# A change to a kernel

A Trainium2 kernel in raw Bass. Each change is traced through the code before it is run; then its result is given, and at the end why.

## The inputs

From the reference program:

~~~python
kernel_name = 'mk_xattn_seq_d1_seqx_r4_088bf2'
_drawn_inputs = setup_inputs
def setup_inputs(seed: int=0):
    np.random.seed(seed)
    _w = jnp.asarray
    def _rec_inputs():
        import jax
        import jax.numpy as jnp
        _rk = jax.random.key(seed)
        x = -0.000719 + 1.001 * jax.random.normal(jax.random.fold_in(_rk, 1), (8, 112, 320), jnp.float32)
        _lenS = 112 - jax.random.randint(jax.random.fold_in(_rk, 7), (8,), 0, max(1, 112 // 4) + 1, jnp.int32)
        _lenS2 = 375 - jax.random.randint(jax.random.fold_in(_rk, 8), (8,), 0, max(1, 375 // 4) + 1, jnp.int32)
        _ctx_2048P = jax.random.normal(jax.random.fold_in(_rk, 11), (8, 16, 512), jnp.float32)
        _ctx_2048c = jax.random.dirichlet(jax.random.fold_in(_rk, 511), 0.3 * jnp.ones((16,), jnp.float32), (8, 375))
        _ctx_2048t = jnp.einsum('bsk,bkd->bsd', _ctx_2048c, _ctx_2048P)
        _ctx_2048t = _ctx_2048t * jax.lax.rsqrt(jnp.mean(jnp.square(_ctx_2048t)) + 1e-12) * 0.953939
        ctx_2048 = 0.00257118 + 0.99863 * (_ctx_2048t + 0.3 * jax.random.normal(jax.random.fold_in(_rk, 611), (8, 375, 512), jnp.float32))
        fside_S_0 = jax.random.uniform(jax.random.fold_in(_rk, 12), (112,), jnp.float32, 0.0, 0.999706)
        return (x, ctx_2048, fside_S_0)
    x, ctx_2048, fside_S_0 = _rec_inputs()
    def _L0_xattn_setup():
        import jax, jax.numpy as jnp
        import numpy as np
        HEADS = 20
        NUM_TOKENS = 4
        IP_SCALE = 1.0
        SEM_SCALE = 0.5
        RESCALE = 1.0
        EPS = 1e-12
        def _l2norm(x, axis=-1):
            n = jnp.sqrt(jnp.sum(x * x, axis=axis, keepdims=True))
            return x / jnp.maximum(n, EPS)
        key = jax.random.key(seed)
        ks = jax.random.split(key, 10)
        B, S, C = (2, 256, 320)
        T, E = (81, 512)
        inp = {'hidden_states': jax.random.normal(ks[0], (B, S, C), jnp.float32), 'encoder_hidden_states': jax.random.normal(ks[1], (B, T, E), jnp.float32), 'spatial_mask': jax.random.uniform(ks[2], (S,), jnp.float32), 'W_q': jax.random.normal(ks[3], (C, C), jnp.float32) * C ** (-0.5), 'W_k': jax.random.normal(ks[4], (E, C), jnp.float32) * E ** (-0.5), 'W_v': jax.random.normal(ks[5], (E, C), jnp.float32) * E ** (-0.5), 'W_k_ip': jax.random.normal(ks[6], (E, C), jnp.float32) * E ** (-0.5), 'W_v_ip': jax.random.normal(ks[7], (E, C), jnp.float32) * E ** (-0.5), 'W_out': jax.random.normal(ks[8], (C, C), jnp.float32) * C ** (-0.5), 'b_out': jnp.zeros((C,), jnp.float32)}
        return inp
    _L0_xattn_all = _L0_xattn_setup()
    _L0_xattn_in = {k: v for k, v in _L0_xattn_all.items() if k in ('W_q', 'W_k', 'W_v', 'W_k_ip', 'W_v_ip', 'W_out', 'b_out')}
    del _L0_xattn_all
    return {'x': x, 'ctx_2048': ctx_2048, 'fside_S_0': fside_S_0, 'L0_xattn_W_q': _L0_xattn_in['W_q'], 'L0_xattn_W_k': _L0_xattn_in['W_k'], 'L0_xattn_W_v': _L0_xattn_in['W_v'], 'L0_xattn_W_k_ip': _L0_xattn_in['W_k_ip'], 'L0_xattn_W_v_ip': _L0_xattn_in['W_v_ip'], 'L0_xattn_W_out': _L0_xattn_in['W_out'], 'L0_xattn_b_out': _L0_xattn_in['b_out']}
def setup_inputs(seed=0):
    import zlib
    import numpy as np
    out = dict(_drawn_inputs(seed))
    spreads = {'L0_xattn_b_out': (0.0, 0.1)}
    factors = {}
    for name, (base, spread) in spreads.items():
        noise = np.random.default_rng([zlib.crc32(name.encode()), seed]).standard_normal(out[name].shape)
        drawn = base * np.exp(spread * noise) if base else spread * noise
        out[name] = jnp.asarray(drawn.astype(out[name].dtype))
    for name, factor in factors.items():
        out[name] = (out[name] * factor).astype(out[name].dtype)
    return out
~~~

## The kernel

This version passes the check below. Parts that the changes do not touch are left out, as marked.

~~~python
import numpy as np
import concourse.bass as bass
from concourse import mybir
from contextlib import ExitStack
B, S, C, E = 8, 112, 320, 512
NTOK, NIP = 375, 4
T = NTOK - NIP
H, D = 20, 16
NG = 5
TP = 384
KW = T + 1
KH = KW // 2
KT = 2 * TP
IP0 = KW
EPS = 1e-12
NP = NTOK + 1
MV = 22
ROWS = (128, 128, T - 256)
CW = (128, 128, 64)
GOFF = (0, 384, 640)
STACK = ((0, 3), (1, 2), (2, 1))
FILLS = 17
FIRST, REST = 2, 6
HH = 10
K0 = (len(STACK) + 6) * 16
WARM = 15
KQ = (len(STACK) + 6) * 16
def kq(b):
    return KQ * (b // 3) + (16 * len(STACK) if b % 3 == 0 else KQ + 16)
def spread(core, *others):
    keyed = []
    for w, units in enumerate((core,) + others):
        keyed += [((k + 0.5) / len(units), w, u) for k, u in enumerate(units)]
    return [u for _, _, u in sorted(keyed, key=lambda t: (t[0], t[1]))]
def flat(units):
    return [v for u in units for v in (u if isinstance(u, list) else [u])]
ROUNDS = ("S0 K0 m g m K1 S1 m v S2 m G0 m",
          "S0 m g m K2 m S1 v m S2 G1 m",
          "S0 m T0 T1 g m r0 G2 m S1 m pw v S2 m V0",
          "Kr S0 r1 m g m V1 m S1 m m v r2 S2 mT z V2",
          "p E g pT v cT S0 S1 o S2")
EARLY = ("K0 S0 m g m S1 K1 S2 m m m",
         "S0 m g m S1 K2 m S2 v m m",
         "S0 m g m S1 m v S2 V0 m m",
         "Kr S0 m g m V1 m S1 m m v S2 mT V2",
         "E g2 g1 S0 g0 S1 v S2")
LATE = "p S0 g2 g1 pT g0 S1 v cT S2 o"
LAST = ("S0 g2 S1 g1 g0 S2 v T0 T1",
        "S0 r0 pw g2 S1 g1 g0 S2 v",
        "S0 r1 g2 S1 g1 r2 g0 S2 v",
        "S0 z g2 S1 g1 p g0 S2 v pT T0'",
        "g2 cT r0' pw' g1 o g0 r1' v vW r2' z' p'")
def master_schedule():
    def split(b):
        return [("E", b, 0), ("El", b, 0), ("E", b, 1), ("El", b, 1)]
    qs = [[("q", c, n) for c in range(3)] for n in range(2)]
    order = [("w", 0)] + split(0) + qs[0]
    order += [("K", 0, c) for c in range(3)] + [("Kr", 0), ("w", 1)] + qs[1] + [("kip", c) for c in range(3)] + [("vip",)] + split(1)
    order += [("G", 0, i) for i in range(3)] + [("K", 1, c) for c in range(3)] + [("Kr", 1)]
    side = [("V", 0, 0), ("V", 0, 1), ("V", 0, 2)] + [("qip", b) for b in range(B)]
    side = spread(side, [("max", 0, h) for h in range(H)])
    cut = side.index(("qip", 3))
    order += side[:cut] + split(2) + side[cut:]
    order += [("mT", 0), ("G", 1, 0), ("G", 1, 1), ("St", 0, 0), ("G", 1, 2), ("St", 0, 1), ("St", 0, 2)]
    for b in range(B):
        n, f = b + 1, b - 1
        maxes = iter([("max", n, h) for h in range(H)])
        for r, words in enumerate(LAST if n == B else ROUNDS if b else EARLY):
            g = NG * b + r
            unit = {"S0": ("St", g + 1, 0), "S1": ("St", g + 1, 1), "S2": ("St", g + 1, 2)} if g + 1 < NG * B else {}
            if g:
                unit.update({"v": ("pv", g - 1)})
            if n < B:
                unit.update({"V0": ("V", n, 0), "V1": ("V", n, 1), "V2": ("V", n, 2), "mT": ("mT", n)})
            if b and n < B:
                unit.update({"G0": ("G", n, 0), "G1": ("G", n, 1), "G2": ("G", n, 2)})
            if n + 1 < B:
                unit.update({"K0": ("K", n + 1, 0), "K1": ("K", n + 1, 1), "K2": ("K", n + 1, 2), "Kr": ("Kr", n + 1)})
            if b:
                unit.update({"T0": ("T", f, 0), "T1": ("T", f, 1), "pw": ("pw", f, 0), "r0": ("r", f, 0, 0), "r1": ("r", f, 0, 1),
                             "r2": ("r", f, 0, 2), "z": ("z", f, 0), "p": ("p", f, 0), "pT": ("pT", f), "cT": ("cT", f),
                             "o": ("o", f)})
            if n == B:
                unit.update({"vW": ("vW", b)})
                unit.update({"T0'": ("T", b, 0), "pw'": ("pw", b, 0), "r0'": ("r", b, 0, 0), "r1'": ("r", b, 0, 1),
                             "r2'": ("r", b, 0, 2), "z'": ("z", b, 0), "p'": ("p", b, 0)})
            if b in (B - 3, B - 2) and r == NG - 1:
                words = LATE
            for w in words.split():
                if w == "g":
                    order += [("gram", g, j) for j in (2, 1, 0)]
                elif w in ("g2", "g1", "g0"):
                    order.append(("gram", g, int(w[1])))
                elif w == "m":
                    order += [u for u in [next(maxes, None)] if u and n < B]
                elif w == "E":
                    order += split(b + 3) if b + 3 < B else []
                elif w in unit:
                    order.append(unit[w])
    b = B - 1
    order += [("pv", NG * B - 1), ("T", b, 1), ("vWo", b), ("end", 0), ("pw", b, 1), ("cT", b), ("ot", b), ("end", 1), ("z", b, 1), ("end", 2)]
    order += [("pT", b), ("o", b)]
    return order
def behind(order):
    out, held = [], []
    for u in order:
        if u[0] in ("K", "G") and u[1] >= 2:
            out, held = out + held, [u]
        else:
            out.append(u)
            if u[0] in ("max", "gram", "mT", "o"):
                out, held = out + held, []
    return out + held
RING = ("K", "G", "V", "T", "pT", "cT", "o", "max", "mT")
NR = 3
PRO = ("q", "kip", "vip", "qip")
def heads(b, i):
    return slice(0, H) if b < B - 1 else (slice(0, 12), slice(12, H))[i]
def build(nc, xT, xr, ctxT, ctxip, mask, wq, wk, wv, wkip, wvip, wout, bout, ident_d, hm_q, hm_v, krow, out):
    f32, bf16 = mybir.dt.float32, mybir.dt.bfloat16
    ALU = mybir.AluOpType
    ACT = mybir.ActivationFunctionType
    AX = mybir.AxisListType
    order = master_schedule()
    seq = {u: n for n, u in enumerate([u for u in order if u[0] in RING])}
    posp = {u: n for n, u in enumerate([u for u in order if u[0] in PRO])}
    kd = nc.dram_tensor("kd", [2, 3, C, TP], bf16, kind="Internal").ap()
    qd = nc.dram_tensor("qd", [2, 3, 4, C, S], bf16, kind="Internal").ap()
    vd = nc.dram_tensor("vd", [B, NIP, C], f32, kind="Internal").ap()
    ctx = ExitStack()
    with ctx:
        def sb(name, shape, dt=f32):
            return ctx.enter_context(nc.sbuf_tensor(name, shape, dt))
        def sem(name):
            return ctx.enter_context(nc.semaphore(name))
# ... lines 136 to 155 left out
        ET_IP = sb("ET_IP", [128, 4, B * NIP])
# ... lines 157 to 163 left out
        ident = sb("ident", [128, 128])
# ... lines 165 to 171 left out
        OT = [sb(f"OT{i}", [128, NG, S]) for i in range(2)]
        R = sb("R", [S, H, 32])
# ... lines 174 to 181 left out
        tn = sb("tn", [S, H, D])
        pTs = sb("pTs", [H * NIP, S])
        cTs = sb("cTs", [128, 3, S])
# ... lines 185 to 193 left out
        vr = [vx[0:H * NIP, C * i:C * i + C] for i in range(2)]
# ... lines 195 to 203 left out
        P = [ctx.enter_context(nc.psum_tensor(f"P{i}", [128, 512], f32)) for i in range(2)]
        Y = [ctx.enter_context(nc.psum_tensor(f"Y{i}", [128, 512], f32)) for i in range(2)]
        O = ctx.enter_context(nc.psum_tensor("O", [128, 512], f32))
        PR = [ctx.enter_context(nc.psum_tensor(f"PR{i}", [128, 512], f32)) for i in range(NR)]
# ... lines 208 to 236 left out
        s_xr = [sem(f"s_xr{i}") for i in range(2)]
        s_ring = sem("s_ring")
        s_free = [sem(f"s_free{i}") for i in range(NR)]
        s_kh = sem("s_kh")
        s_kres = sem("s_kres")
# ... lines 242 to 244 left out
        s_ms = sem("s_ms")
        s_mr = [sem(f"s_mr{i}") for i in range(2)]
        s_st = sem("s_st")
        s_exp = sem("s_exp")
        s_er = sem("s_er")
        s_gram = sem("s_gram")
        s_P = sem("s_P")
        s_S = sem("s_S")
        s_o = sem("s_o")
        s_pv = sem("s_pv")
        s_ot = sem("s_ot")
        s_R = sem("s_R")
        s_sd = sem("s_sd")
        s_clamp = sem("s_clamp")
        s_rd = sem("s_rd")
        s_tn = sem("s_tn")
        s_nip = sem("s_nip")
        s_zs = sem("s_zs")
        s_zx = sem("s_zx")
        s_z = sem("s_z")
        s_ze = sem("s_ze")
        s_zr = sem("s_zr")
        s_pl = sem("s_pl")
        s_p = sem("s_p")
        s_pTs = sem("s_pTs")
        s_cTs = sem("s_cTs")
        s_vp = sem("s_vp")
        s_va = sem("s_va")
        s_xb = sem("s_xb")
        s_fin = sem("s_fin")
        s_out = [sem(f"s_out{i}") for i in range(2)]
        s_d = sem("s_d")
        s_a = sem("s_a")
        def transposed(b, n):
            cut = 3 if b == B - 1 else 4
            return (0, cut) if n == 0 else (cut, NG)
        def filled(eng, u):
            eng.wait_ge(s_ring, seq[u] + 1)
        def freed(eng, n):
            eng.wait_ge(s_free[n % NR], n // NR + 1)
        block = ctx.enter_context(nc.Block())
        def written(b):
            return 64 * b
        def q_written(eng, halves=2):
            for n in range(halves):
                eng.wait_ge(s_qw[n], 16 * 3)
        @block.sync
        def _(sp):
            def load_q(b):
                o = 0
                arrived = s_kr[b % 3] if b else s_k0
                for i, n in STACK:
                    for _ in range(n):
                        sp.dma_start(qst[b % 3][o:o + D, :, :].rearrange("d h s -> d (h s)"),
                                     qd[b // 4, i, b % 4].rearrange("(d h) s -> d (h s)", d=D)).then_inc(arrived, 16)
                        o += D
            def load_k(b):
                o = 0
                for i, n in STACK:
                    sp.dma_start(kst[b % 3][o:o + D * n, :, :].rearrange("d h t -> d (h t)"),
                                 kd[b % 2, 0:n].rearrange("j (d h) t -> (j d) (h t)", d=D)).then_inc(s_kr[b % 3], 16)
                    o += D * n
            def load_k_first():
                for hs, arrived in ((slice(0, HH), s_k0), (slice(HH, H), s_kr[0])):
                    o = 0
                    for i, n in STACK:
                        sp.dma_start(kst[0][o:o + D * n, hs, :],
                                     kd[0, 0:n].rearrange("j (d h) t -> (j d) h t", d=D)[:, hs, :]).then_inc(arrived, 16)
                        o += D * n
            def load_e(b):
                if b < B:
                    filled(sp, ("K", b - 1, 2))
                    sp.dma_start(et[:, :, :], ctxT[b]).then_inc(s_et, 16)
            def load_x(n):
                for c in range(3):
                    sp.dma_start(xT_s[0:CW[c], c, 448 * n:448 * n + 448],
                                 xT[128 * c:128 * c + CW[c], 448 * n:448 * n + 448]).then_inc(s_x[n], 16)
            load_x(0)
            sp.dma_start(wk_s, wk.rearrange("(c p) n -> p c n", p=128)).then_inc(s_wk, 16)
            sp.dma_start(et[:, :, :], ctxT[0]).then_inc(s_et, 16)
            load_x(1)
            ip = [(ET_IP[:, :, :], ctxip), (hq[:, :, :], hm_q), (wkip_s, wkip.rearrange("(c p) n -> p c n", p=128)),
                  (wvip_s, wvip.rearrange("(c p) n -> p c n", p=128))]
            first = [(kst[0][96:99, :, :], krow.rearrange("r (h t) -> r h t", h=H)), (ident[:, :], ident_d)]
            rest = [(hv[:, :], hm_v), (mask_s[:, :], mask), (bias[:, :], bout.partition_broadcast(S))]
            rest += [(wo_s[0:CW[c], c, :], wout[128 * c:128 * c + CW[c], :]) for c in range(3)]
            assert len(first) == FIRST and len(rest) == REST
            for u in order:
                if u[0] == "q":
                    c, n, w = u[1], u[2], CW[u[1]]
# ... lines 335 to 357 left out
                elif u[0] == "K" and u[2] == 2:
# ... lines 359 to 361 left out
                    if b >= 2:
                        sp.wait_ge(s_kr[(b - 2) % 3], kq(b - 2))
                        if b == 2:
                            sp.wait_ge(s_k0, K0)
                    for c in range(2):
                        sp.dma_start(kd[b % 2, :, 128 * c:128 * c + 128, :].rearrange("j p t -> p j t"),
# ... lines 368 to 371 left out
                if u[0] == "Kr":
# ... lines 373 to 377 left out
                    if b >= 3:
                        sp.wait_ge(s_st, 3 * NG * (b - 2))
                        filled(sp, ("max", b - 3, H - 1))
                    if b == 1:
# ... lines 382 to 397 left out
                if u[0] == "St" and u[1] % NG == 1 and u[2] == 0 and u[1] // NG < B - 2:
                    b = u[1] // NG + 2
                    if b > 2:
                        sp.wait_ge(s_st, 3 * NG * (b - 2))
                        filled(sp, ("max", b - 3, H - 1))
                    load_q(b)
                if u[0] == "St" and u[1] % NG == 0 and u[2] == 0:
# ... lines 405 to 407 left out
                    if b >= 2:
                        filled(sp, ("cT", b - 2))
                    sp.dma_start(vr[b % 2], vd[b].unsqueeze(0).broadcast_to([H, NIP, C])).then_inc(s_vr[b % 2], 16)
                    if b >= 2:
                        sp.wait_ge(s_fin, b - 1)
# ... lines 413 to 423 left out
        def _(pool):
            fills = [0]
            def fill(region, value):
                pool.memset(region, value).then_inc(s_set, 1)
                fills[0] += 1
                pool.wait_ge(s_set, fills[0])
# ... lines 430 to 450 left out
            def link(ins):
                chain[0] += 1
                ins.then_inc(s_pl, 1)
                pool.wait_ge(s_pl, chain[0])
            for u in order:
# ... lines 456 to 472 left out
                if u[0] == "gram" and u[2] < 2 and u[1] < NG * B - 1:
                    g, j = u[1], u[2]
                    total = pa[g % 2]
                    pool.wait_ge(s_P, 3 * g + 3 - j)
                    if j == 0:
                        pool.wait_ge(s_S, 2 * g + 1)
# ... lines 479 to 485 left out
                if u[0] == "T":
# ... lines 487 to 489 left out
                    if i == 0:
                        pool.wait_ge(s_vr[b % 2], 16 * (b // 2 + 1))
                        pool.tensor_tensor(vr[b % 2], vr[b % 2], hv[:, :], ALU.mult).then_inc(s_vb, 1)
                    if (b, i) != (B - 1, 1) and (i == 1 or b == B - 1):
                        hs = heads(b, i)
# ... lines 495 to 505 left out
                if u[0] in ("r", "p"):
# ... lines 507 to 515 left out
                    elif u[3] == 0:
# ... lines 517 to 519 left out
                        pool.tensor_tensor(tn[:, hs, :], R[:, hs, 0:D], rden[:, hs].unsqueeze(2).broadcast_to([S, w, D]),
                                           ALU.mult).then_inc(s_tn, 1)
                    elif u[3] == 1:
                        if b == 0:
# ... lines 524 to 541 left out
        def _(act):
            for c in range(3):
                act.dma_start(wq_s[0:CW[c], c, :], wq[128 * c:128 * c + CW[c], :]).then_inc(s_x[0], 16)
            act.dma_start(wv_s, wv.rearrange("(c p) n -> p c n", p=128)).then_inc(s_wr_, 16)
            for u in order:
                k = u[0]
                bank = PR[seq[u] % NR] if k in RING else None
                if u == ("w", 0):
                    act.wait_ge(s_wk, 16)
                    act.activation(wk2[:, :, :], wk_s[:, :, 256:C], ACT.Copy)
                    act.activation(wkh[:, :, :], wk_s[:, :, 0:256], ACT.Copy).then_inc(s_wh, 1)
                elif u == ("w", 1):
                    act.wait_ge(s_wr_, 16)
                    act.activation(wvh[:, :, :], wv_s, ACT.Copy).then_inc(s_wh, 1)
                elif k == "E":
                    b, sl = u[1], slice(2 * u[2], 2 * u[2] + 2)
                    act.wait_ge(s_et, 16 * (b + 1))
                    if b >= 2:
                        filled(act, ("V", b - 2, 2))
                    act.activation(eh[b % 2][:, sl, :], et[:, sl, :], ACT.Copy).then_inc(s_eh, 1)
                elif k in PRO:
                    act.wait_ge(s_pp, posp[u] + 1)
# ... lines 564 to 568 left out
                    elif k == "kip":
                        act.activation(kipT[0:CW[u[1]], u[1], :], src[0:CW[u[1]], 0:32], ACT.Copy).then_inc(s_pa, 1)
                    elif k == "vip":
                        act.activation(vip, src[0:32, 0:C], ACT.Copy).then_inc(s_pa, 1)
                    else:
                        act.activation(Sip[:, u[1], :], src[0:S, 0:80], ACT.Copy).then_inc(s_pa, 1)
                elif k == "K":
                    b, c, w = u[1], u[2], (KW, KW, KH)[u[2]]
                    filled(act, u)
                    if b:
                        act.wait_ge(s_kw, written(b))
                    act.activation(ks[:, 0, TP * c:TP * c + w], bank[:, 0:w], ACT.Copy).then_inc(s_kh, 1)
                elif k == "G":
                    b, i, r = u[1], u[2], ROWS[u[2]]
                    filled(act, u)
                    if b == 0:
                        act.wait_ge(s_set, FILLS)
                    if b >= 2:
                        act.wait_ge(s_gram, 3 * NG * (b - 1))
                    a = min(128, T - 128 * i)
                    act.activation(Gh[b % 2][0:r, GOFF[i]:GOFF[i] + a], bank[0:r, 0:a], ACT.Copy)
                    rest = T - 128 * i - a
                    if rest:
                        act.activation(Gh[b % 2][0:r, GOFF[i] + a:GOFF[i] + a + rest], bank[0:r, a:a + rest],
                                              ACT.Copy, scale=2.0)
                    if b >= 2:
                        act.wait_ge(s_pv, NG * (b - 1))
                    act.activation(Vt[b % 2][0:r, i, :, 16:20],
                                   bank[0:r, IP0 - 128 * i:NP - 128 * i].unsqueeze(1).broadcast_to([r, H, NIP]),
                                   ACT.Copy).then_inc(s_gh, 1)
                elif k == "V":
                    b, i, r = u[1], u[2], ROWS[u[2]]
                    filled(act, u)
                    if b >= 2:
                        act.wait_ge(s_pv, NG * (b - 1))
                    act.activation(Vt[b % 2][0:r, i, :, 0:D], bank[0:r, 0:C].rearrange("p (h d) -> p h d", d=D),
                                   ACT.Copy).then_inc(s_free[seq[u] % NR], 1)
                elif k == "St":
                    g, c = u[1], u[2]
                    act.wait_ge(s_st, 3 * g + c + 1)
# ... lines 609 to 613 left out
                    if g >= 2:
                        act.wait_ge(s_gram, 3 * (g - 1))
                    act.activation(er[g % 2][:, 448 * c:448 * c + 448], e, ACT.Copy).then_inc(s_er, 1)
                elif k == "pv":
                    g = u[1]
                    b, r = divmod(g, NG)
                    act.wait_ge(s_pv, g + 1)
                    if b >= 2:
                        filled(act, ("T", b - 2, 1))
                    sl = (g % 4) * S
                    act.activation(OT[b % 2][:, r, :], O[:, sl:sl + S], ACT.Copy).then_inc(s_ot, 1)
                elif k == "T":
                    b, n = u[1], u[2]
                    filled(act, u)
                    if b:
                        act.wait_ge(s_p, b)
                    lo, hi = transposed(b, n)
                    act.activation(R[:, 4 * lo:4 * hi, :], bank[0:S, 0:128 * (hi - lo)].rearrange("p (h d) -> p h d", d=32),
                                   ACT.Copy).then_inc(s_free[seq[u] % NR], 1)
                elif k == "z":
                    hs = heads(u[1], u[2])
                    act.wait_ge(s_z, u[1] + u[2] + 1)
                    act.activation(pe_[:, hs, :], z[:, hs, :], ACT.Exp).then_inc(s_ze, 1)
                elif k == "vW":
                    act.wait_ge(s_vp, 1)
                    filled(act, ("K", u[1], 2))
                    act.wait_ge(s_el, 2 * B)
                    for c, w in enumerate(CW):
                        last = act.activation(vrT[0:w, c, :], P[1][0:w, 80 * c:80 * c + 80], ACT.Copy)
                    last.then_inc(s_va, 1)
                elif k == "ot":
                    act.wait_ge(s_vp, 2)
                    act.activation(vrWo, P[0][0:80, 0:C], ACT.Copy).then_inc(s_va, 1)
                elif k == "pT":
                    filled(act, u)
                    act.activation(pTs[:, :], bank[0:80, 0:S], ACT.Copy).then_inc(s_free[seq[u] % NR], 1)
                elif k == "cT":
                    filled(act, u)
                    act.activation(cTs[:, 0:2, :], bank[:, 0:2 * S].rearrange("p (c s) -> p c s", c=2), ACT.Copy)
                    act.activation(cTs[0:64, 2, :], bank[0:64, 2 * S:3 * S], ACT.Copy).then_inc(s_free[seq[u] % NR], 1)
        @block.vector
        def _(dve):
            chain = [0]
            def link(ins):
                chain[0] += 1
                ins.then_inc(s_d, 1)
                dve.wait_ge(s_d, chain[0])
            dve.memset(O[:, :], 0.0).then_inc(s_o, 1)
            for u in behind(order):
                k = u[0]
                bank = PR[seq[u] % NR] if k in RING else None
                if k == "El" and u[1] < 2:
                    b, sl = u[1], slice(2 * u[2], 2 * u[2] + 2)
                    dve.wait_ge(s_eh, 2 * b + u[2] + 1)
                    dve.tensor_tensor(el[b % 2][:, sl, :], et[:, sl, :], eh[b % 2][:, sl, :].bitcast(f32),
                                      ALU.subtract).then_inc(s_el, 1)
                if u == ("w", 0):
                    dve.wait_ge(s_wh, 1)
                    dve.tensor_tensor(wkl[:, :, :], wk_s[:, :, 0:256], wkh[:, :, :].bitcast(f32), ALU.subtract).then_inc(s_wl, 1)
                if u == ("w", 1):
                    dve.wait_ge(s_wh, 2)
                    dve.tensor_tensor(wvl[:, :, :], wv_s, wvh[:, :, :].bitcast(f32), ALU.subtract).then_inc(s_wl, 1)
                if k == "q":
                    c, n, w = u[1], u[2], CW[u[1]]
                    i = posp[u]
                    dve.wait_ge(s_pa, i + 1)
# ... lines 680 to 686 left out
                elif u == ("V", 0, 0):
                    dve.wait_ge(s_wi, 16 * 4)
                    dve.tensor_tensor(sq[:, :, :], ET_IP[:, :, :], ET_IP[:, :, :], ALU.mult).then_inc(s_sq, 1)
                    for c, w in enumerate(CW):
                        dve.wait_ge(s_pa, posp[("kip", c)] + 1)
                        src = kipT[0:w, c, :].rearrange("p (b n) -> p b n", b=B).unsqueeze(2).broadcast_to([w, B, H, NIP])
# ... lines 693 to 695 left out
                elif k == "K":
                    b, c, w = u[1], u[2], (KW, KW, KH)[u[2]]
                    dve.wait_ge(s_kh, 3 * b + c + 1)
                    if c == 0 and b >= 2:
                        dve.wait_ge(s_ksp, b - 1)
                    dve.tensor_tensor(kr[:, TP * c:TP * c + w], bank[:, 0:w], ks[:, 0, TP * c:TP * c + w],
                                      ALU.subtract).then_inc(s_kres, 1)
                    dve.wait_ge(s_kres, 3 * b + c + 1)
                    dve.sem_inc(s_free[seq[u] % NR], 1)
                    if b == 0:
                        if c == 0:
# ... lines 707 to 710 left out
                elif k == "G":
# ... lines 712 to 720 left out
                    if rest:
                        low = dve.scalar_tensor_tensor(gl[0:r, o + a:o + a + rest], bank[0:r, a:a + rest], 2.0,
                                                       gh[0:r, o + a:o + a + rest].bitcast(f32), ALU.mult, ALU.subtract)
                    low.then_inc(s_free[seq[u] % NR], 1)
                elif k == "max":
                    b, h = u[1], u[2]
                    filled(dve, u)
                    dve.tensor_reduce(mx[b % 2][:, h:h + 1], bank[0:S, 0:T], AX.X, ALU.max).then_inc(s_free[seq[u] % NR], 1)
                elif k == "mT":
                    b = u[1]
# ... lines 731 to 734 left out
                    link(dve.tensor_scalar(ma[:, 0, :], p, -1.0, None, ALU.mult))
                    dve.scalar_tensor_tensor(mr[:, :], p, -1.0, ma[:, 0, :], ALU.mult, ALU.subtract).then_inc(s_free[seq[u] % NR], 1)
                    freed(dve, seq[u])
                    link(dve.tensor_copy(ma[:, 1, :], mr[:, :]))
                    dve.tensor_tensor(ma[:, 2, :], mr[:, :], ma[:, 1, :], ALU.subtract).then_inc(s_ms, 1)
                elif k == "gram":
# ... lines 741 to 749 left out
                    dve.tensor_tensor((pz, pm, pa[g % 2])[j], eb[g % 3][:, 448 * j:448 * j + 448], Y[y % 2][:, 0:448],
                                      ALU.mult).then_inc(s_P, 1)
                elif k == "T" and u == ("T", 0, 1):
                    dve.wait_ge(s_nq, 3)
# ... lines 754 to 758 left out
                elif k == "end":
# ... lines 760 to 762 left out
                    if u[1] == 0:
# ... lines 764 to 767 left out
                        dve.tensor_tensor(tn[:, hs, :], R[:, hs, 0:D], rden[:, hs].unsqueeze(2).broadcast_to([S, w, D]),
                                          ALU.mult).then_inc(s_tn, 1)
                        link(dve.tensor_tensor(zz, R[:, hs, 16:20],
                                               nip[:, NIP * b:NIP * b + NIP].unsqueeze(1).broadcast_to([S, w, NIP]), ALU.mult))
# ... lines 772 to 788 left out
                elif k in ("r", "p"):
# ... lines 790 to 796 left out
                    elif u[3] == 0:
# ... lines 798 to 801 left out
                        if b:
                            dve.wait_ge(s_tn, b)
                        dve.reciprocal(rden[:, hs], R[:, hs, 20]).then_inc(s_rd, 1)
                    elif u[3] == 2:
# ... lines 806 to 809 left out
                elif k == "o":
# ... lines 811 to 813 left out
                    rr = res[b % 2][:, :]
                    dve.tensor_tensor(rr, bank[0:S, 0:C], rr, ALU.add).then_inc(s_free[seq[u] % NR], 1)
                    freed(dve, seq[u])
                    dve.sem_inc(s_fin, 1)
# ... lines 818 to 822 left out
        def _(pe):
            def mm(o, st, mv, start, stop, **kw):
                return pe.matmul(o, st, mv, start=start, stop=stop, **kw)
            pe.wait_ge(s_set, 1)
            for _ in range(WARM):
                mm(Y[1][:, 0:448], Gh[0][:, 0:128], Gh[0][:, 0:448], True, True)
            for u in order:
# ... lines 830 to 869 left out
                elif k == "K":
# ... lines 871 to 881 left out
                    else:
                        for i in range(4):
                            for n in range(2):
                                last = mm(bank[64 * n:64 * n + 64, 0:KH], wk2[:, i, :], et[:, i, KH * n:KH * n + KH], i == 0, i == 3)
                    last.then_inc(s_ring, 1)
                elif k == "G":
                    b, j, r = u[1], u[2], ROWS[u[2]]
                    d = bank[0:r, 0:NP - 128 * j]
                    for i in range(4):
# ... lines 891 to 894 left out
                        last = mm(d, tl[:, sl], th[:, ml], False, i == 3)
                    last.then_inc(s_ring, 1)
                elif k == "V":
                    b, j, r = u[1], u[2], ROWS[u[2]]
# ... lines 899 to 901 left out
                    for i in range(4):
                        mm(bank[0:r, 0:C], eh[b % 2][:, i, sl], wvh[:, i, :], i == 0, False)
                        mm(bank[0:r, 0:C], eh[b % 2][:, i, sl], wvl[:, i, :], False, False)
                        last = mm(bank[0:r, 0:C], el[b % 2][:, i, sl], wvh[:, i, :], False, i == 3)
                    last.then_inc(s_ring, 1)
                elif k == "max":
                    b, h = u[1], u[2]
                    if b == 0 and h == 0:
                        pe.wait_ge(s_k0, K0)
                    if h == (0 if b else HH):
                        pe.wait_ge(s_kr[b % 3], kq(b))
                    mm(bank[0:S, 0:T], qst[b % 3][0:96, h, :], kst[b % 3][0:96, h, 0:T], True, True).then_inc(s_ring, 1)
                elif k == "mT":
                    b = u[1]
                    if b == 0:
                        pe.wait_ge(s_w, 16 * FIRST)
                    freed(pe, seq[("max", b, H - 1)])
                    pe.transpose(bank[0:H, 0:S], mx[b % 2][:, :], ident[0:S, 0:S]).then_inc(s_ring, 1)
                elif k == "St":
                    g, c = u[1], u[2]
# ... lines 922 to 926 left out
                    if n >= 2:
                        pe.wait_ge(s_exp, n - 1)
                    if r == 0 and c == 0:
                        pe.wait_ge(s_mr[b % 2], 48 * (b // 2 + 1))
                    for j in range(4):
                        h = 4 * r + j
                        last = mm(P[n % 2][:, S * j:S * j + S], kst[b % 3][0:99, h, 128 * c:128 * c + 128],
                                  qst[b % 3][:, h, :], True, True)
                    last.then_inc(s_st, 1)
                elif k == "gram":
                    g, j = u[1], u[2]
                    b, r = divmod(g, NG)
                    y = 3 * g + 2 - j
                    if y >= 2:
                        pe.wait_ge(s_P, y - 1)
                    if j == 2 and r == 0:
                        freed(pe, seq[("G", b, 2)])
                    if j == 2:
                        pe.wait_ge(s_er, 3 * g + 3)
                    d = Y[y % 2][:, 0:448]
                    for i in range(j + 1):
                        o = GOFF[i] + 128 * (j - i)
                        mv = er[g % 2][:, 448 * i:448 * i + 448]
                        mm(d, Gh[b % 2][:, o:o + 128], mv, i == 0, False)
                        last = mm(d, Gl[b % 2][:, o:o + 128], mv, False, i == j)
                    last.then_inc(s_gram, 1)
                elif k == "pv":
                    g = u[1]
                    b, r = divmod(g, NG)
                    if g == 0:
                        pe.wait_ge(s_nq, 3)
                    if r == 0:
                        freed(pe, seq[("V", b, 2)])
                    if g:
                        pe.wait_ge(s_ot, g)
                    sl = (g % 4) * S
                    for c in range(3):
                        for j in range(4):
                            mm(O[32 * j:32 * j + MV, sl:sl + S], Vt[b % 2][:, c, 4 * r + j, :],
                               eb[g % 3][:, 448 * c + S * j:448 * c + S * j + S], c == 0, False)
                    parts = [pa[g % 2]] if g < NG * B - 1 else [pa[g % 2], pm, pz]
                    for n, part in enumerate(parts):
                        if g < NG * B - 1:
                            pe.wait_ge(s_S, 2 * g + 2)
                        else:
                            pe.wait_ge(s_P, 3 * g + n + 1)
                        for j in range(4):
                            last = mm(O[32 * j:32 * j + MV, sl:sl + S], usel[:, :],
                                      part[:, S * j:S * j + S], False, n + 1 == len(parts))
                    last.then_inc(s_pv, 1)
                elif k == "T":
                    b, n = u[1], u[2]
                    lo, hi = transposed(b, n)
                    pe.wait_ge(s_ot, NG * b + hi)
                    for r in range(lo, hi):
                        last = pe.transpose(bank[0:S, 128 * (r - lo):128 * (r - lo) + 128], OT[b % 2][:, r, :], ident[:, :])
                    last.then_inc(s_ring, 1)
                elif k == "pT":
                    b = u[1]
                    pe.wait_ge(s_p, b + (2 if b == B - 1 else 1))
                    pe.transpose(bank[0:80, 0:S], pe_[:, :, :].rearrange("p h n -> p (h n)"), ident[0:S, 0:S]).then_inc(s_ring, 1)
                elif k == "cT":
                    b = u[1]
                    pe.wait_ge(s_vb, b + 1)
                    pe.wait_ge(s_tn, b + (2 if b == B - 1 else 1))
                    if b < B - 1:
                        freed(pe, seq[("pT", b)])
                    t = tn[:, :, :].rearrange("p h d -> p (h d)")
                    for c in range(3):
                        o = bank[0:CW[c], S * c:S * c + S]
                        last = mm(o, t[:, 128 * c:128 * c + CW[c]], ident[0:S, 0:S], True, b == B - 1)
                        if b < B - 1:
                            last = mm(o, vr[b % 2][:, 128 * c:128 * c + CW[c]], pTs[:, :], False, True)
                    last.then_inc(s_ring, 1)
                elif k == "vW":
                    b = u[1]
                    pe.wait_ge(s_vb, b + 1)
                    pe.wait_ge(s_exp, 3 * NG * B)
                    for c in range(3):
                        last = pe.transpose(P[1][0:CW[c], 80 * c:80 * c + 80], vr[b % 2][:, 128 * c:128 * c + CW[c]], ident[0:80, 0:80])
                    last.then_inc(s_vp, 1)
                elif k == "vWo":
                    b = u[1]
                    pe.wait_ge(s_va, 1)
                    for c in range(3):
                        last = mm(P[0][0:80, 0:C], vrT[0:CW[c], c, :], wo_s[0:CW[c], c, :], c == 0, c == 2)
                    last.then_inc(s_vp, 1)
                elif k == "ot":
                    b = u[1]
                    n = seq[("o", b)]
                    freed(pe, n - NR)
                    freed(pe, seq[("cT", b)])
                    for c in range(3):
                        mm(PR[n % NR][0:S, 0:C], cTs[0:CW[c], c, :], wo_s[0:CW[c], c, :], c == 0, False)
                elif k == "o" and u[1] == B - 1:
                    b = u[1]
                    pe.wait_ge(s_va, 2)
                    freed(pe, seq[("pT", b)])
                    mm(bank[0:S, 0:C], pTs[:, :], vrWo, False, True).then_inc(s_ring, 1)
                elif k == "o":
                    b = u[1]
                    if b == 0:
                        pe.wait_ge(s_w2, 16 * REST)
                    freed(pe, seq[("cT", b)])
                    for c in range(3):
                        last = mm(bank[0:S, 0:C], cTs[0:CW[c], c, :], wo_s[0:CW[c], c, :], c == 0, c == 2)
                    last.then_inc(s_ring, 1)
def kernel(x, ctx_2048, fside_S_0, L0_xattn_W_q, L0_xattn_W_k, L0_xattn_W_v, L0_xattn_W_k_ip, L0_xattn_W_v_ip,
           L0_xattn_W_out, L0_xattn_b_out):
    import ml_dtypes
    import concourse.bacc as bacc
    from concourse.bass_utils import run_bass_kernel_spmd
    x = np.asarray(x)
    ctxv = np.asarray(ctx_2048)
    c = np.arange(3 * 128)
    by_d = np.arange(C).reshape(H, D).T.reshape(C)
    hm_q = ((c.reshape(3, 128).T[:, :, None] % H == np.arange(H)) & (c.reshape(3, 128).T[:, :, None] < C)).astype(np.float32)
    hm_v = (np.arange(H * NIP)[:, None] // NIP == np.arange(C)[None, :] // D).astype(np.float32)
    ctxT = np.zeros((B, 128, 4, NP), np.float32)
    cols = ctxv.transpose(0, 2, 1).reshape(B, 4, 128, NTOK).transpose(0, 2, 1, 3)
# ... lines 1047 to 1067 left out
    }
    nc = bacc.Bacc("TRN2", target_bir_lowering=False, num_devices=1)
    args = {n: nc.dram_tensor(n, a.shape, mybir.dt.from_np(a.dtype), kind="ExternalInput").ap() for n, a in arrays.items()}
    out = nc.dram_tensor("out", (B, S, C), mybir.dt.float32, kind="ExternalOutput").ap()
# ... lines 1072 to 1075 left out
~~~

## The check

Each version is built for the chip and then run in the instruction-level simulator with its race detector on. The run must end, and the outputs must be finite and agree with the reference within bounds. A version can fail by a data race, a semaphore race, a deadlock, NaN or inf, wrong values, a read of memory that it has not written, or a refusal by the build. The simulator fills memory that was never written with NaN and refuses most reads of bytes that still belong to an earlier tile.

## Change 1, to the kernel above

~~~diff
--- before.py
+++ after.py
@@ -36,19 +36,19 @@
     return [v for u in units for v in (u if isinstance(u, list) else [u])]
 ROUNDS = ("S0 K0 m g m K1 S1 m v S2 m G0 m",
           "S0 m g m K2 m S1 v m S2 G1 m",
-          "S0 m T0 T1 g m r0 G2 m S1 m pw v S2 m V0",
+          "S0 m g2 T0 T1 g1 g0 m r0 G2 m S1 m pw v S2 m V0",
           "Kr S0 r1 m g m V1 m S1 m m v r2 S2 mT z V2",
           "p E g pT v cT S0 S1 o S2")
-EARLY = ("K0 S0 m g m S1 K1 S2 m m m",
+EARLY = ("m S0 m K1 g m S1 m S2 m",
          "S0 m g m S1 K2 m S2 v m m",
          "S0 m g m S1 m v S2 V0 m m",
          "Kr S0 m g m V1 m S1 m m v S2 mT V2",
-         "E g2 g1 S0 g0 S1 v S2")
-LATE = "p S0 g2 g1 pT g0 S1 v cT S2 o"
+         "E g v S0 S1 S2")
+LATE = "p g pT v S0 cT S1 S2 o"
 LAST = ("S0 g2 S1 g1 g0 S2 v T0 T1",
         "S0 r0 pw g2 S1 g1 g0 S2 v",
         "S0 r1 g2 S1 g1 r2 g0 S2 v",
-        "S0 z g2 S1 g1 p g0 S2 v pT T0'",
+        "S0 z g2 p S1 g1 g0 S2 v pT T0'",
         "g2 cT r0' pw' g1 o g0 r1' v vW r2' z' p'")
 def master_schedule():
     def split(b):
@@ -61,7 +61,7 @@
     side = spread(side, [("max", 0, h) for h in range(H)])
     cut = side.index(("qip", 3))
     order += side[:cut] + split(2) + side[cut:]
-    order += [("mT", 0), ("G", 1, 0), ("G", 1, 1), ("St", 0, 0), ("G", 1, 2), ("St", 0, 1), ("St", 0, 2)]
+    order += [("mT", 0)] + [("G", 1, i) for i in range(3)] + [("St", 0, 0), ("St", 0, 1), ("K", 2, 0), ("St", 0, 2)]
     for b in range(B):
         n, f = b + 1, b - 1
         maxes = iter([("max", n, h) for h in range(H)])
@@ -98,7 +98,8 @@
                 elif w in unit:
                     order.append(unit[w])
     b = B - 1
-    order += [("pv", NG * B - 1), ("T", b, 1), ("vWo", b), ("end", 0), ("pw", b, 1), ("cT", b), ("ot", b), ("end", 1), ("z", b, 1), ("end", 2)]
+    order += [("pv", NG * B - 1), ("T", b, 1), ("cT0", b), ("vWo", b, 0), ("end", 0), ("pw", b, 1)]
+    order += [("cT", b), ("ot", b, 0), ("vWo", b, 1), ("ot", b, 1), ("end", 1), ("z", b, 1), ("end", 2)]
     order += [("pT", b), ("o", b)]
     return order
 def behind(order):
@@ -269,6 +270,8 @@
         s_pTs = sem("s_pTs")
         s_cTs = sem("s_cTs")
         s_vp = sem("s_vp")
+        s_cp = sem("s_cp")
+        s_ca = sem("s_ca")
         s_va = sem("s_va")
         s_xb = sem("s_xb")
         s_fin = sem("s_fin")
@@ -641,12 +644,19 @@
                     for c, w in enumerate(CW):
                         last = act.activation(vrT[0:w, c, :], P[1][0:w, 80 * c:80 * c + 80], ACT.Copy)
                     last.then_inc(s_va, 1)
-                elif k == "ot":
+                elif k == "vWo" and u[2] == 1:
                     act.wait_ge(s_vp, 2)
                     act.activation(vrWo, P[0][0:80, 0:C], ACT.Copy).then_inc(s_va, 1)
                 elif k == "pT":
                     filled(act, u)
                     act.activation(pTs[:, :], bank[0:80, 0:S], ACT.Copy).then_inc(s_free[seq[u] % NR], 1)
+                elif k == "cT0":
+                    act.wait_ge(s_cp, 1)
+                    act.activation(cTs[:, 0, :], PR[seq[("cT", u[1])] % NR][:, 0:S], ACT.Copy).then_inc(s_ca, 1)
+                elif k == "cT" and u[1] == B - 1:
+                    filled(act, u)
+                    act.activation(cTs[:, 1, :], bank[:, S:2 * S], ACT.Copy)
+                    act.activation(cTs[0:64, 2, :], bank[0:64, 2 * S:3 * S], ACT.Copy).then_inc(s_free[seq[u] % NR], 1)
                 elif k == "cT":
                     filled(act, u)
                     act.activation(cTs[:, 0:2, :], bank[:, 0:2 * S].rearrange("p (c s) -> p c s", c=2), ACT.Copy)
@@ -985,18 +995,30 @@
                     b = u[1]
                     pe.wait_ge(s_p, b + (2 if b == B - 1 else 1))
                     pe.transpose(bank[0:80, 0:S], pe_[:, :, :].rearrange("p h n -> p (h n)"), ident[0:S, 0:S]).then_inc(s_ring, 1)
+                elif k == "cT0":
+                    b = u[1]
+                    n = seq[("cT", b)]
+                    freed(pe, n - NR)
+                    pe.wait_ge(s_tn, b + 1)
+                    t = tn[:, :, :].rearrange("p h d -> p (h d)")
+                    pe.transpose(PR[n % NR][:, 0:S], t[:, 0:128], ident[0:S, 0:S]).then_inc(s_cp, 1)
+                elif k == "cT" and u[1] == B - 1:
+                    b = u[1]
+                    pe.wait_ge(s_tn, b + 2)
+                    t = tn[:, :, :].rearrange("p h d -> p (h d)")
+                    for c in (1, 2):
+                        last = pe.transpose(bank[0:CW[c], S * c:S * c + S], t[:, 128 * c:128 * c + CW[c]], ident[0:S, 0:S])
+                    last.then_inc(s_ring, 1)
                 elif k == "cT":
                     b = u[1]
                     pe.wait_ge(s_vb, b + 1)
-                    pe.wait_ge(s_tn, b + (2 if b == B - 1 else 1))
-                    if b < B - 1:
-                        freed(pe, seq[("pT", b)])
+                    pe.wait_ge(s_tn, b + 1)
+                    freed(pe, seq[("pT", b)])
                     t = tn[:, :, :].rearrange("p h d -> p (h d)")
                     for c in range(3):
                         o = bank[0:CW[c], S * c:S * c + S]
-                        last = mm(o, t[:, 128 * c:128 * c + CW[c]], ident[0:S, 0:S], True, b == B - 1)
-                        if b < B - 1:
-                            last = mm(o, vr[b % 2][:, 128 * c:128 * c + CW[c]], pTs[:, :], False, True)
+                        mm(o, t[:, 128 * c:128 * c + CW[c]], ident[0:S, 0:S], True, False)
+                        last = mm(o, vr[b % 2][:, 128 * c:128 * c + CW[c]], pTs[:, :], False, True)
                     last.then_inc(s_ring, 1)
                 elif k == "vW":
                     b = u[1]
@@ -1008,15 +1030,19 @@
                 elif k == "vWo":
                     b = u[1]
                     pe.wait_ge(s_va, 1)
-                    for c in range(3):
+                    for c in ((0, 1), (2,))[u[2]]:
                         last = mm(P[0][0:80, 0:C], vrT[0:CW[c], c, :], wo_s[0:CW[c], c, :], c == 0, c == 2)
-                    last.then_inc(s_vp, 1)
+                    if u[2]:
+                        last.then_inc(s_vp, 1)
                 elif k == "ot":
-                    b = u[1]
+                    b, part = u[1], u[2]
                     n = seq[("o", b)]
-                    freed(pe, n - NR)
-                    freed(pe, seq[("cT", b)])
-                    for c in range(3):
+                    if part == 0:
+                        freed(pe, n - NR)
+                        pe.wait_ge(s_ca, 1)
+                    else:
+                        freed(pe, seq[("cT", b)])
+                    for c in ((0,), (1, 2))[part]:
                         mm(PR[n % NR][0:S, 0:C], cTs[0:CW[c], c, :], wo_s[0:CW[c], c, :], c == 0, False)
                 elif k == "o" and u[1] == B - 1:
                     b = u[1]
~~~

### Trace

1. Hunks in order.
- Schedule strings: `ROUNDS[2]` puts g2 before T0, T1. `EARLY[0]` drops K0 and moves m, K1 and g. `EARLY[4]` and `LATE` run all three grams before S0. `LAST[3]` moves p before S1. Touches `s_er`, `s_gram`, `s_P`, `s_st`, ring sequence numbers.
- Prologue order: G(1,0..2) together, then St(0,0), St(0,1), K(2,0), St(0,2).
- Tail order: new units cT0, vWo 0/1, ot 0/1.
- New semaphores `s_cp`, `s_ca`.
- ScalarE: the `vrWo` copy moves to vWo 1. cT0 copies columns 0:S of cT's ring bank into `cTs[:, 0, :]`. The last cT copies chunks 1 and 2.
- TensorE cT: for b = 7, one transpose in cT0 and two in cT, all into `PR[seq[("cT", 7)] % NR]`. For b < 7 the code is only simplified.
- TensorE vWo split around ot 0 in `P[0]`; ot split, with waits on `s_ca` and on freed cT.

2. Unit counts in the schedule. `EARLY[0]` has five m as before; the five rounds give 5+5+5+5+0 = 20 = H. `ROUNDS[2]` still has five m. K(2,0) is now in the prologue, K(2,1) in `EARLY[0]`, K(2,2) in `EARLY[1]`, so each occurs once and in order, and `dve.wait_ge(s_kh, 3 * b + c + 1)` still matches. Grams keep the order 2, 1, 0 in each round, which `y = 3 * g + 2 - j` needs. The counts hold.

3. Can the earlier K(2,0) deadlock through `behind`? VectorE holds K(2,0) until the next max, gram, mT or o. The next unit of that kind is max(1,0), the first word of `EARLY[0]`. VectorE runs max(1,0), then K(2,0). On the ring K(2,0) = n, max(1,0) = n+1, max(1,1) = n+2, K(2,1) = n+3. K(2,1) needs slot n freed, and VectorE frees it straight after max(1,0). max(1,0) needs slot n−2, G(1,1), and G(1,·) is not held since `u[1] >= 2` fails. `split(2)` stands earlier in the prologue, so E(2) precedes K(2,0). ScalarE's `act.wait_ge(s_kw, written(2))` depends on K(1) writes issued at K(1,2), also earlier. No cycle is visible in the printed lines.

4. Grams before S0 (`EARLY[4]`, `LATE`). Gram g waits `s_er >= 3g+3`, given by St(g,0..2) of the previous round. The passing `ROUNDS[4]` is not relied on; the waits themselves close it. St(g+1,c) on ScalarE waits `s_gram >= 3g`, met by gram g−1. pv(g−1) waits `s_ot >= g−1` and `s_S >= 2g`, both from earlier units. In `ROUNDS[2]`, T(f,1) waits `s_ot >= 5f+5`, from pv(5b−1) issued in round 0. Partly left out: kernel (lines 830–869, 495–541, 772–809, the ring prologue and the pool and vector tail code); these are not guessed at.

5. Ring slots in the tail. The RING units after pT(6) are T(7,0), cT(6), o(6), T(7,1), cT(7), pT(7), o(7). cT0, vWo and ot are not in RING. With n = seq of cT(7): n−3 = cT(6), n−2 = o(6), n−1 = T(7,1), n+1 = pT(7), n+2 = o(7). cT0's `freed(pe, n - NR)` waits for ScalarE's copy of cT(6), which carries the `s_free` increment. The bank is free before cT0's transpose writes it.

6. Is cT0's input ready? It reads `t[:, 0:128]`, heads 0 to 7, inside `heads(7, 0) = slice(0, 12)`. `s_tn` is raised once per r(f,0,0) for f = 0..6, giving 7, and r0' raises it to 8 = b+1. The ninth increment comes from VectorE's end 0, which lies in the other half. Could end 0's increment meet the wait for 8 in place of r0'? end 0's ordering lines are left out, so no finding is drawn here. The later wait for b+2 = 9 covers both halves for chunks 1 and 2. Transposes take fp32 `tn` and `ident[0:S, 0:S]` and write [128, 112], [128, 112], [64, 112] into PSUM, legal shapes ending at column 336 of 512.

7. Overwrite of `cTs[:, 0, :]` by ScalarE's cT0. The previous reader is TensorE's o(6). ScalarE waits on `s_cp`, raised by the cT0 transpose, issued after o(6)'s matmuls on the same engine. The Trainium skill, "PSUM — Partial Sum Buffer", states that matmuls start and complete in program order, so this closes.

8. Bank `PR[n % 3]` between ScalarE's cT0 read and TensorE's cT(7) writes. TensorE's stream: cT0 transpose, vWo 0, then cT(7), then ot 0. cT(7) waits on `pe.wait_ge(s_tn, b + 2)` and at most on the release of slot n−3, which predates cT0. The only wait on `s_ca` is in ot 0, after cT(7). So is ScalarE's read of `[:, 0:S]` ordered before the writes to `[0:128, S:2S]` and `[0:64, 2S:3S]` by way of `s_tn`? Value 9 comes from VectorE's end 0, which reads `R[:, hs, 0:D]`, written by ScalarE's T(7,1) copy. On ScalarE that copy comes before cT0's copy: the order is pv, T(7,1), cT0. end 0 therefore needs nothing from cT0's copy, and `s_ca` is a new name that no omitted line can wait on. ScalarE's units between cT0 and cT are vWo 0, end 0 and pw, which have no ScalarE branch, and cT itself waits for TensorE. No chain leads from cT0's copy to cT(7)'s transposes.

The two accesses use disjoint columns but one bank and the same quadrants 0 to 3. The Trainium skill, "PSUM — Partial Sum Buffer", states that two engines on one bank and quadrant collide even at disjoint columns, and that guarding must go by bank, not address. In the passing code cT(7) wrote all three chunks before `s_ring` let ScalarE read. This is an unordered TensorE write against a ScalarE read of one bank.

9. Remaining places. vWo 0 sets start at c = 0 in `P[0]`; between it and vWo 1 TensorE writes only ring banks, so the written bits survive and c = 2 accumulates. ScalarE reads `P[0]` after `s_vp >= 2`, raised once by vW and once by vWo 1. ot 0 writes bank (n+2)%3 after `freed` of T(7,1) and `s_ca >= 1`. ot 1 waits for freed cT(7). pT(7) writes bank (n+1)%3, leaving the o(7) group intact until `s_va >= 2`. The transposes in cT(7) may clear bits, but not the data of chunk 0. `wo_s` was awaited at o(0). ScalarE order cT(7), vWo 1 against TensorE cT(7), ot 0, vWo 1, ot 1 forms no cycle.

10. Weighing. The schedule moves and the split accumulations close on quoted waits. The fault of step 8 is structural: no semaphore orders the pair on any schedule, though the actual overlap in time may be small, and a detector working by bytes alone would miss it. The forecast is a PSUM bank conflict in the tail of batch 7, reported as a data race.

Verdict before the run: it fails with a data race (chance of passing: 25 in 100).

### Result

The version failed with a data race.

~~~text
PsumBankConflict: PSUM bank conflict (core 0): PE WRITE(PR1) and the earlier Activation READ(PR1) both use PSUM bank 6, partitions 0-31, and nothing orders them: the earlier instruction is Activation instruction #482 and engine PE is only synchronized with Activation instructions through #481.
Prior Instruction I-2112 : ACT Activation wait:S[s_cp]>=1 out=[dt.float32@cTs_set:[[336, 128], [1, 112]]] in=[dt.float32@PR1_set:[[512, 128], [1, 112]], 0, 1, 0] func=ActivationFunctionType.Copy  update:S[s_ca]++1
Current Instruction I-6881 :  PE Matmult wait:S[s_tn]>=9 out=[dt.float32@PR1_set+112:[[512, 128], [1, 112]]] in=[dt.float32@ident_set:[[128, 112], [1, 112]], dt.float32@tn_set+128:[[320, 112], [1, 128]]] start_tensor_calc=True stop_tensor_calc=True is_transpose=True tile_size=(128, 128) tile_position=(0, 0) 
~~~

## Trying a fix

Step 8 found this. The Activation read of `PR1`, bank 6, is cT0's copy (`s_cp` >= 1), and the PE write at column 112 is cT(7)'s first transpose (`s_tn` >= 9). That transpose must wait for the copy's own increment of `s_ca`.

~~~diff
--- before.py
+++ after.py
@@ -1005,4 +1005,5 @@
                 elif k == "cT" and u[1] == B - 1:
                     b = u[1]
+                    pe.wait_ge(s_ca, 1)
                     pe.wait_ge(s_tn, b + 2)
                     t = tn[:, :, :].rearrange("p h d -> p (h d)")
~~~

The copy raises `s_ca` at its completion, so both transposes now follow its read. No cycle arises: the copy needs only `s_cp` and earlier ScalarE units, and TensorE issues cT0 before cT(7). The split stays. The remaining risk is `s_tn`: cT0 waits for 8 while VectorE's end 0 raises 9, and the order of that increment after Pool's eighth rests on omitted lines. It is likely ordered, through the p' unit. Chance of passing: 86 in 100.

The patched version passed the check.

The run confirms that `pe.wait_ge(s_ca, 1)` before cT(7)'s two transposes closes the conflict, and no second fault showed; the patched version was not run on a chip. It cures the fault. It gives up the overlap of cT0's copy with those transposes and makes ot 0's wait on `s_ca` redundant. Placing ot 0 before cT in the order would use that wait instead; that order was not run. The forecast's order through p' guesses at left-out lines.

## Why change 1 failed

The rule that decides is in the Trainium skill, "PSUM — Partial Sum Buffer": two engines that access one bank and quadrant at the same time collide even at disjoint columns. In the original kernel all three chunks were written before `last.then_inc(s_ring, 1)`, and `filled(act, u)` held ScalarE back.

On a chip (not run), an overlap in time would raise `PSUM_COLLISION` and could give ScalarE wrong data for `cTs`.

The trace in hindsight. Step 8 decided it, and it holds. The result settles step 10's doubt: the detector judges two engines' accesses to PSUM by bank and quadrant, not by bytes. Step 8's "at most on the release of slot n−3" rested on the left-out ring prologue. Step 3 rested on left-out lines for `s_kw`, and step 6 for the `s_tn` counts and end 0's ordering. The patched version leaves those places untouched and passes, which agrees with their having no fault but does not show the left-out lines.

To carry over. When a PSUM fill is split so that one part is copied out early while TensorE still writes later parts, check that those later writes are ordered after the copy, by its semaphore or by a chain of waits that starts from its completion, or go to another bank or quadrant; disjoint columns in one bank and quadrant do not protect them.
